# A change to a kernel

A Trainium2 kernel in raw Bass. Each change is traced through the code before it is run; then its result is given, and at the end why.

## The inputs

From the reference program:

~~~python
kernel_name = 'mk_adaln_d1_jaxref_r8_563a82'
_drawn_inputs = setup_inputs
def setup_inputs(seed: int=0):
    np.random.seed(seed)
    _w = jnp.asarray
    def _L0_attn_setup():
        import jax, jax.numpy as jnp
        import numpy as np
        D_HEAD = 64
        MASK_FILL = -1000000.0
        key = jax.random.key(seed)
        ks = jax.random.split(key, 5)
        batch, seq, d_model, n_heads, d_head = (4, 256, 128, 16, D_HEAD)
        bound_qkv = float(np.sqrt(6.0 / (d_model + n_heads * d_head)))
        bound_out = float(np.sqrt(6.0 / (d_head + n_heads * d_model)))
        return {'resid': jax.random.normal(ks[0], (batch, seq, d_model), dtype=jnp.float32), 'W_Q': jax.random.uniform(ks[1], (d_model, n_heads, d_head), jnp.float32, -bound_qkv, bound_qkv), 'W_K': jax.random.uniform(ks[2], (d_model, n_heads, d_head), jnp.float32, -bound_qkv, bound_qkv), 'W_V': jax.random.uniform(ks[3], (d_model, n_heads, d_head), jnp.float32, -bound_qkv, bound_qkv), 'W_out': jax.random.uniform(ks[4], (d_head, n_heads, d_model), jnp.float32, -bound_out, bound_out), 'b_out': jnp.zeros((d_model,), dtype=jnp.float32)}
    _L0_attn_in = _L0_attn_setup()
    def _L0_ffn_setup():
        import jax, jax.numpy as jnp
        import numpy as np
        from jax import lax
        D = 128
        H = 512
        E = 8
        TOPK = 2
        key = jax.random.key(seed)
        ks = jax.random.split(key, 7)
        s = 0.02
        return {'x': jax.random.normal(ks[0], (2, 256, D), dtype=jnp.float32), 'W1': jax.random.normal(ks[1], (E, D, H), dtype=jnp.float32) * s, 'b1': jnp.zeros((E, H), dtype=jnp.float32), 'W2': jax.random.normal(ks[2], (E, H, D), dtype=jnp.float32) * s, 'b2': jnp.zeros((E, D), dtype=jnp.float32), 'Wr': jax.random.normal(ks[3], (D, E), dtype=jnp.float32) * s, 'br': jnp.zeros((E,), dtype=jnp.float32)}
    _L0_ffn_in = _L0_ffn_setup()
    _L0_c = _w((lambda *s: np.random.randn(*s).astype(np.float32) * 0.05)(16, 128))
    _L0_wmod = _w((lambda *s: np.random.randn(*s).astype(np.float32) * 0.05)(128, 6 * 128) * 128 ** (-0.5))
    _d = {'L0_attn_resid': _L0_attn_in['resid'], 'L0_attn_W_Q': _L0_attn_in['W_Q'], 'L0_attn_W_K': _L0_attn_in['W_K'], 'L0_attn_W_V': _L0_attn_in['W_V'], 'L0_attn_W_out': _L0_attn_in['W_out'], 'L0_attn_b_out': _L0_attn_in['b_out'], 'L0_ffn_W1': _L0_ffn_in['W1'], 'L0_ffn_b1': _L0_ffn_in['b1'], 'L0_ffn_W2': _L0_ffn_in['W2'], 'L0_ffn_b2': _L0_ffn_in['b2'], 'L0_ffn_Wr': _L0_ffn_in['Wr'], 'L0_ffn_br': _L0_ffn_in['br'], 'L0_c': _L0_c, 'L0_wmod': _L0_wmod}
    _x0 = _d['L0_attn_resid']
    _d['L0_attn_resid'] = jax.random.normal(jax.random.fold_in(jax.random.key(seed), 1), (16, 512, 128), dtype=_x0.dtype)
    del _x0
    return _d
def setup_inputs(seed=0):
    import zlib
    import numpy as np
    out = dict(_drawn_inputs(seed))
    spreads = {'L0_attn_b_out': (0.0, 0.338),
     'L0_ffn_b1': (0.0, 0.8),
     'L0_ffn_b2': (0.0, 0.487),
     'L0_ffn_br': (0.0, 0.46)}
    factors = {'L0_attn_W_Q': 8.0,
     'L0_attn_W_K': 8.0,
     'L0_attn_W_V': 4.134,
     'L0_attn_W_out': 4.081,
     'L0_ffn_W1': 5.97,
     'L0_ffn_W2': 5.39,
     'L0_ffn_Wr': 3.655}
    for name, (base, spread) in spreads.items():
        noise = np.random.default_rng([zlib.crc32(name.encode()), seed]).standard_normal(out[name].shape)
        drawn = base * np.exp(spread * noise) if base else spread * noise
        out[name] = jnp.asarray(drawn.astype(out[name].dtype))
    for name, factor in factors.items():
        out[name] = (out[name] * factor).astype(out[name].dtype)
    return out
~~~

## The kernel

This version passes the check below. Parts that the changes do not touch are left out, as marked.

~~~python
from contextlib import ExitStack
import concourse.bass as bass
from concourse import mybir
F32 = mybir.dt.float32
F32R = mybir.dt.float32r
ALU = mybir.AluOpType
ACT = mybir.ActivationFunctionType
AX = mybir.AxisListType
ds = bass.ds
P = 128
EPS = 1e-5
NEG = -1e30
# ... lines 13 to 20 left out
V_CHUNKS_FIRST = [[], [0, 1, 2, 3], [4], [5], [6], [7], [], [8]]
def chunks(p, first, last):
    now = (V_CHUNKS_FIRST if first else V_CHUNKS)[p]
    return [] if last and p == 7 else now
# ... lines 25 to 31 stand in the diff
def ahead_before(e):
    return sum(len(AHEAD[i]) for i in range(e))
def adaln_moe_kernel(nc, resid, W_Q, W_K, W_V, W_out, b_out, W1, b1, W2, b2, Wr, br, c_in, wmod, out):
    B, S, D = resid.shape
    NH, DH = W_Q.shape[1], W_Q.shape[2]
    E, _, H = W1.shape
    NT = S // P
    NP = NH // 2
    HC = H // P
    QK = NH * DH
    SCALE = float(DH) ** -0.5
    assert D == P and S == 512 and DH == 64 and NP == 8 and E == 8 and HC == 4 and B >= 4
    with ExitStack() as ctx:
        def sb(name, shape, dt=F32, at=ctx):
            return at.enter_context(nc.sbuf_tensor(name, shape, dt))
        def sem(name):
            return ctx.enter_context(nc.semaphore(name))
        banks = ctx.enter_context(nc.psum_tensor("banks", [P, 8, 512], F32))
        z_bank, q_bank, k_bank = banks[:, 0, :], banks[:, 1, :], banks[:, 2, :]
        s_banks = [banks[:, 2 + i, :] for i in range(4)]
        o_bank, spare, g_bank = banks[:, 3, :], banks[:, 6, :], banks[:, 7, :]
        V_BANK = [spare, o_bank]
        S_BANK = [s_banks[0:2], s_banks[2:4], [spare, g_bank]]
        T_PAIR, T_PAIR_END = [6, 0, 4], [0, 4, 6]
        T_PLACE = [2, 3, 1]
        x_all = sb("x_all", [P, B * NT, D])
        ident = sb("ident", [P, P])
        mod_cols = sb("mod_cols", [P, 6, B])
# ... lines 60 to 70 left out
        xn = sb("xn", [P, NT, D])
        hf = sb("hf", [P, S])
        def pair(per, b, p):
            return per * NP * b + per * p
        def wait_alone(engine, semaphore, count):
            engine.wait_ge(semaphore, count)
            engine.nop(nofuse=True)
# ... lines 78 to 102 left out
        def turned(u, first_bank):
            two = banks[:, first_bank:first_bank + 2, :]
            if u < 2:
                return (probs_T[:, u, 0:1024].rearrange("p (j a s) -> p j a s", a=2, s=DH),
# ... lines 107 to 112 stand in the diff
            return before(*before(b, p))
        def three_before(b, p):
            return before(*two_before(b, p))
        def after(b, p):
            return (b, p + 1) if p < NP - 1 else (b + 1, 0)
        x_in = sem("x_in")
        with ExitStack() as pa:
# ... lines 120 to 130 left out
            attn_T = sa("attn_T", [P, S])
# ... lines 132 to 137 left out
        with ExitStack() as pb:
# ... lines 139 to 191 left out
            Y_LAST = [banks[:, 5, 0:2 * P], banks[:, 0, 0:2 * P]]
            hT_bank, wT_bank, out_bank = banks[:, 6, :], banks[:, 6, :], banks[:, 7, :]
# ... lines 194 to 212 left out
            r_stat, r_mv, r_eps, r_rstd, r_xn = (sem(f"r_{n}") for n in ("stat", "mv", "eps", "rstd", "xn"))
            r_T_ps, r_full, r_hi, r_lo = (sem(f"r_{n}") for n in ("T_ps", "full", "hi", "lo"))
# ... lines 215 to 249 left out
            z_ps = sem("z_ps")
            v_ps = sem("v_ps")
            lnT_ps = sem("lnT_ps")
            o_ps = sem("o_ps")
            oT_ps = sem("oT_ps")
# ... lines 255 to 261 left out
            o_half = sem("o_half")
# ... lines 263 to 265 left out
            t_dve = sem("t_dve")
            s_masked = sem("s_masked")
# ... lines 268 to 271 left out
            ln_xn = sem("ln_xn")
            h_rest = sem("h_rest")
            o_gated = sem("o_gated")
            x_mid = sem("x_mid")
# ... lines 276 to 278 left out
            with nc.Block() as block:
                @block.sync
                def _(sp):
# ... lines 282 to 329 left out
                    for half in range(2):
                        sp.wait_ge(y_out, B + half)
                        sp.dma_start(out[B - 1, half * 2 * P:(half + 1) * 2 * P].rearrange("(t p) d -> p t d", p=P),
                                     y_result[:, 2 * half:2 * half + 2, :]).then_inc(stored, 16)
                    sp.wait_ge(stored, 16 * (B + 1))
                @block.gpsimd
                def _(pool):
# ... lines 337 to 342 left out
                    pool.memset(ident[:, :], 0.0).then_inc(pool_zero, 1)
# ... lines 344 to 354 left out
                    for half in range(2):
                        pool.dma_start(raw_wo[half * DH:(half + 1) * DH, :].rearrange("p (n d) -> p n d", n=NP),
                                       wo_v[half]).then_inc(load_w[3], 16)
# ... lines 358 to 361 left out
                    def router_inv_std(b):
                        wait_alone(pool, r_mv, NT * b + NT)
                        pool.tensor_scalar(var_eps[:, :], meanvar[:, :, 1], EPS, 1.0, ALU.add, ALU.mult).then_inc(r_eps, 1)
# ... lines 365 to 368 left out
                    def add_expert(b, e):
# ... lines 370 to 372 left out
                        pool.tensor_tensor(acc[:, :], acc[:, :], y_w[:, :], ALU.add).then_inc(y_summed, 1)
                    def body(b, first, last):
                        for p in range(NP):
# ... lines 376 to 379 left out
                            wait_alone(pool, rden, pair(1, b, p) + 1)
# ... lines 381 to 388 left out
                    def experts(b, first, last):
# ... lines 390 to 393 left out
                        if first:
                            pool.wait_ge(oT_ps, B)
# ... lines 396 to 399 left out
                def _(pe):
# ... lines 401 to 405 left out
                    def project_q(b, p):
                        pe.wait_ge(h_rest, b + 1)
                        if not isinstance(b, int) or b > 0 or p > 0:
                            pe.wait_ge(q_lo, pair(1, b, p))
                        cols = slice(p * P, (p + 1) * P)
                        split_product(q_bank, (wq[0][:, cols], wq[1][:, cols]), h_cols).then_inc(qk_ps, 1)
                    def project_k(b, p):
                        if not isinstance(b, int) or b > 0 or p > 0:
# ... lines 414 to 424 stand in the diff
                            pe.wait_ge(k_lo, pair(1, b, p) + 1)
                        if young and not begin:
                            pe.wait_ge(s_masked, (2, 6, 8)[u])
                        if not young and u > 0:
                            pe.wait_ge(t_dve, pair(2, b, p) - (3, 2)[u - 1])
                        for r in UNITS[u]:
                            n = (r + 1) * P
                            at = ROW_IN_BANK[r]
                            rows = slice(r * P, (r + 1) * P)
                            for q, k, start, stop in ((q_hi2, k_hi2, True, False), (q_lo2, k_hi2, False, False),
                                                      (q_hi2, k_lo2, False, True)):
                                for h in range(2):
                                    own = slice(h * DH, (h + 1) * DH)
                                    mm = pe.matmul(S_BANK[u][h][:, at:at + n], q[own, p % 2, rows],
                                                   k[own, p % 2, 0:n], start=start, stop=stop)
                        mm.then_inc(s_ps, 1)
                    T_HEAD = [(0, r) for r in range(4)] + [(1, r) for r in range(1, 4)] + [(3, 3)]
                    T_UNITS = [[(h, c, r, j * DH) for j, (c, r) in enumerate(T_HEAD)] for h in range(2)]
                    T_UNITS.append([(h, 2, r, (2 * h + r - 2) * DH) for h in range(2) for r in (2, 3)])
                    def transposes(b, p, u, first_bank):
                        for h, c, r, at in T_UNITS[u]:
                            src = ROW_AT[r] + c * P
                            for half in range(2):
                                own = slice(half * DH, (half + 1) * DH)
                                mm = pe.transpose(banks[:, first_bank + half, at:at + DH],
                                                  probs[own, p % 2, h, src:src + P], ident[own, own])
                        mm.then_inc(t_ps, 1)
                    def weigh_values(b, p, bank=z_bank):
                        pe.wait_ge(t_dve, pair(2, b, p) + 2)
                        pe.wait_ge(t_act, pair(1, b, p) + 1)
                        pe.wait_ge(v_done, 8 * b + 4 + 4 * (p // 4))
                        for c in range(NT):
                            for h in range(2):
                                n = S - c * P
                                hc = (2 * p + h) * DH
                                mm = pe.matmul(bank[h * DH:(h + 1) * DH, c * P:S], v_sb[:, c, hc:hc + DH],
                                               probs_T[:, h, KEY_AT[c]:KEY_AT[c] + n], start=(c == 0), stop=(c == NT - 1))
                        mm.then_inc(z_ps, 1)
                    def values(b, p, n, i):
                        t, half = i % 4, (i // 4) % 2
                        if i == 8:
                            pe.wait_ge(h_rest, b + 2)
                        pe.wait_ge(s_masked, pair(8, b, p) + (7, 2)[n])
                        toks, cols = slice(t * P, (t + 1) * P), slice(half * 512, half * 512 + 512)
                        split_product(V_BANK[n], (h_hi[:, toks], h_lo[:, toks]),
                                      (wv[0][:, cols], wv[1][:, cols])).then_inc(v_ps, 1)
                    def project_out(b, half, masked, part=range(4), bank=o_bank):
                        pe.wait_ge(z_done, pair(1, b, 4 * half + 4))
                        pe.wait_ge(s_masked, masked)
                        for i in part:
                            p, begin, end = 4 * half + i, i == 0, i == 3
                            pe.matmul(bank, wo[0][:, p, :], z_hi[:, p, :], start=begin, stop=False)
                            pe.matmul(bank, wo[1][:, p, :], z_hi[:, p, :], start=False, stop=False)
# ... lines 478 to 490 stand in the diff
                            mm = pe.transpose(bank[:, t * P:(t + 1) * P], xn[:, t, :], ident[:, :])
                        mm.then_inc(r_T_ps, 1)
                    def router_products(b):
                        pe.wait_ge(r_full, b + 1)
                        for t in range(NT):
                            mm = pe.matmul(logit_T_bank[32 * t:32 * t + E, :], wr_sb[:, :], hf[:, t * P:(t + 1) * P],
                                           start=True, stop=True)
                        mm.then_inc(logit_T_ps, 1)
                    def router_turn(b):
                        pe.wait_ge(logit_T_ok, b)
                        pe.transpose(banks[:, 7, P:2 * P], logits_T[:, :], ident[:, :]).then_inc(r_logit_ps, 1)
                    def router_logits(b, bank):
                        pe.wait_ge(r_full, b + 1)
                        for t in range(NT):
                            mm = pe.matmul(bank[:, t * E:(t + 1) * E], hf[:, t * P:(t + 1) * P],
                                           wr_sb[:, :], start=True, stop=True)
                        mm.then_inc(r_logit_ps, 1)
                    def weights_T(b, bank=wT_bank):
                        pe.wait_ge(r_w, b + 1)
                        pe.transpose(bank[0:NT * E, 0:P], w_now[:, :, :].rearrange("p t e -> p (t e)"), ident[:, :])\
                            .then_inc(r_wT_ps, 1)
                    def first_chunk(b, e, c, begin):
                        if not begin:
                            pe.wait_ge(hid, HC * expert(b, e - 1) + c + 1)
                        cols = slice(c * P, (c + 1) * P)
                        pe.matmul(banks[:, c, :], w1_hi[:, e, cols], h_hi[:, :], start=True, stop=False)
                        pe.matmul(banks[:, c, :], w1_lo[:, e, cols], h_hi[:, :], start=False, stop=False)
                        pe.matmul(banks[:, c, :], w1_hi[:, e, cols], h_lo[:, :], start=False, stop=True)\
# ... lines 519 to 524 left out
                    def second_layer(b, e, young):
                        y_bank = y_banks[e % 2]
                        if not young:
                            pe.wait_ge(y_weighted, expert(b, e) - 1)
                        for c in range(HC):
# ... lines 530 to 533 left out
                            mm = pe.matmul(y_bank, w2_hi[:, e, c, :], lo, start=False, stop=(c == HC - 1))
                        mm.then_inc(y_ps, 1)
                    def sum_T(b):
                        pe.wait_ge(y_gated, b + 1)
                        for t in range(NT):
                            mm = pe.transpose(out_bank[:, t * P:(t + 1) * P], acc_gated[:, t * P:(t + 1) * P],
                                              ident[:, :])
                        mm.then_inc(out_ps, 1)
                    def body(b, first, last):
                        for p in range(NP):
                            begin, young = first and p == 0, first and p < 2
                            has_next = not (last and p == NP - 1)
                            prev, prev2, nxt = before(b, p), two_before(b, p), after(b, p)
                            done = pair(8, b, p)
                            now = chunks(p, first, last)
                            put = chunk_banks(p, first, last)
                            if p > 0 and 1 in chunk_banks(p - 1, first, last):
                                pe.wait_ge(v_done, 8 * b + chunks(p - 1, first, last)[-1] + 1)
                            if p == 0 and not first:
# ... lines 553 to 567 stand in the diff
                            scores(b, p, 2, begin, young)
                            if not young:
                                weigh_values(*prev2)
                            if begin:
# ... lines 572 to 574 left out
                            if begin:
                                pe.wait_ge(w_split, 2)
                            if has_next:
                                pe.wait_ge(s_masked, done + 1)
# ... lines 579 to 582 left out
                                pe.wait_ge(w_split, 4)
                            for n, i in enumerate(now):
                                if n > 1:
                                    pe.wait_ge(v_done, 8 * b + now[n - 2] + 1)
# ... lines 587 to 600 stand in the diff
                                pe.wait_ge(s_masked, done + 1)
                                router_logits(0, k_bank)
# ... lines 603 to 608 stand in the diff
                                    pe.wait_ge(v_done, 8 * b + now[len(put) - 1 - put[::-1].index(0)] + 1)
                                wait_alone(pe, s_masked, done + 8)
                                transposes(*prev, 0, T_PAIR[0])
                                if not young:
                                    pe.wait_ge(z_done, pair(1, *prev))
                                if has_next:
                                    pe.wait_ge(q_lo, pair(1, *nxt) + 1)
                                pe.nop(nofuse=True)
                                transposes(*prev, 1, T_PAIR[1])
                    def keep_busy(n):
                        for _ in range(n):
                            pe.matmul(spare[:, 0:P], ident[:, :], mask_w[:, 384:512], start=True, stop=True)
                    pe.wait_ge(pool_const, 3)
                    pe.wait_ge(load_c, 16)
                    pe.transpose(g_bank[:, 0:B], c_rows, ident[0:B, 0:B]).then_inc(c_ps, 1)
                    def modulation(bank, js):
                        for j in js:
                            mm = pe.matmul(bank[:, j * B:(j + 1) * B], wmod_sb[:, j * D:(j + 1) * D], silu_c,
                                           start=True, stop=True)
                        mm.then_inc(mod_ps, 1)
# ... lines 629 to 631 left out
                    modulation(s_banks[0], (0, 1))
                    modulation(s_banks[1], (2, 3))
                    for t in range(NT):
                        pe.wait_ge(ln_xn, t + 1)
                        mm = pe.transpose(s_banks[3][:, t * P:(t + 1) * P], xn[:, t, :], ident[:, :])
                    mm.then_inc(lnT_ps, 1)
                    modulation(s_banks[1], (4, 5))
# ... lines 639 to 651 left out
                    pe.transpose(g_bank[:, 64:64 + E], b2_rows, ident[0:E, 0:E]).then_inc(b_ps, 1)
                    keep_busy(8)
                    end = B - 1
# ... lines 655 to 663 left out
                    wait_alone(pe, p_norm, pair(8, end, NP))
# ... lines 665 to 667 left out
                    wait_alone(pe, z_done, pair(1, end, NP - 1))
                    transposes(end, NP - 1, 1, T_PAIR_END[1])
                    pe.wait_ge(o_half, B)
                    first_chunk(0, 0, 3, True)
                    weigh_values(end, NP - 1, banks[:, 6, :])
                    weights_T(0, s_banks[2])
# ... lines 674 to 676 left out
                    project_out(end, 1, pair(8, end, NP), bank=s_banks[3])
                    first_chunk(0, 1, 2, False)
                    first_chunk(0, 1, 3, False)
                    def experts(b, first, last):
                        for e in range(E):
# ... lines 682 to 685 left out
                            if first and e == 4:
                                norm_T(b + 1)
# ... lines 688 to 691 left out
                            if first and e == 2:
                                pe.wait_ge(x_mid, B)
                            if first and e > 0:
                                wait_split(pe, 2, e - 1)
                            if e > 0:
                                second_layer(b, e - 1, first and e < 3)
# ... lines 698 to 704 stand in the diff
                                norm_T(b + 1)
                            if not first and not last and e == 4:
                                pe.wait_ge(y_out, b)
                                router_products(b + 1)
# ... lines 709 to 716 left out
                    for half in range(2):
                        cols = slice(half * 2 * P, (half + 1) * 2 * P)
                        for c in range(HC):
                            if half == 0:
                                pe.wait_ge(hid_lo_ok, HC * expert(B - 1, E - 1) + c + 1)
                            hi, lo = hid_hi[:, (E - 1) % 2, c, cols], hid_lo[:, (E - 1) % 2, c, cols]
                            pe.matmul(Y_LAST[half], w2_hi[:, E - 1, c, :], hi, start=(c == 0), stop=False)
                            pe.matmul(Y_LAST[half], w2_lo[:, E - 1, c, :], hi, start=False, stop=False)
                            mm = pe.matmul(Y_LAST[half], w2_hi[:, E - 1, c, :], lo, start=False, stop=(c == HC - 1))
                        mm.then_inc(y_ps, 1)
                    for t in range(NT):
                        if t % 2 == 0:
                            pe.wait_ge(half_gated, t // 2 + 2)
                        mm = pe.transpose(banks[:, 6 + t // 2, t % 2 * P:(t % 2 + 1) * P], acc_gated[:, t * P:(t + 1) * P],
                                          ident[:, :])
                        if t % 2 == 1:
# ... lines 733 to 743 stand in the diff
                        if reused:
                            act.wait_ge(s_ps, pair(3, b, p) - 3)
                        act.activation(q_hi2[:, p % 2, :], q_bank, ACT.Copy).then_inc(q_hi, 1)
                    def round_k(b, p):
                        act.wait_ge(qk_ps, pair(2, b, p) + 2)
                        act.activation(k_hi2[:, p % 2, :], k_bank, ACT.Copy).then_inc(k_hi, 1)
                    def evac_T(b, p, begin, first_bank=T_PAIR[1]):
                        act.wait_ge(t_ps, pair(3, b, p) + T_PLACE[1])
                        if not begin:
                            act.wait_ge(z_ps, pair(1, b, p))
                        act.activation(*turned(1, first_bank), ACT.Copy).then_inc(t_act, 1)
                    def exponentials(b, p, h, u, rows=None):
                        for i, r in enumerate(UNITS[u]):
                            if rows is not None and r not in rows:
                                continue
                            at, n, col = ROW_AT[r], (r + 1) * P, 4 * h + r
                            act.wait_ge(s_masked, pair(8, b, p) + masked_at(h, u) + i + 1)
                            part = probs[:, p % 2, h, at:at + n]
                            act.activation(part, part, ACT.Exp, bias=neg_max[:, p % 2, col:col + 1], scale=-1.0,
                                           accum_out=denom[:, p % 2, col:col + 1]).then_inc(p_exp, 1)
                    def round_h(b):
                        act.wait_ge(h_full, b + 1)
                        if not isinstance(b, int) or b > 0:
                            act.wait_ge(qk_ps, pair(2, b, 0))
                        act.activation(h_hi[:, :], hf[:, :], ACT.Copy).then_inc(h_rounded, 1)
                    def round_z(b, p, bank=z_bank):
                        act.wait_ge(z_ps, pair(1, b, p) + 1)
                        act.activation(z_hi[:, p, :], bank, ACT.Copy).then_inc(z_rounded, 1)
                    def half_out(b):
                        act.wait_ge(o_ps, 2 * b + 1)
                        if not isinstance(b, int) or b > 0:
                            act.wait_ge(o_gated, b)
                        act.activation(o_part[:, :], o_bank, ACT.Identity, bias=bo_gated[:, ds(b, 1)],
                                       scale=gate_cols[:, 0, ds(b, 1)]).then_inc(o_half, 1)
                    def values_out(b, n, i):
                        cols = slice((i // 4) % 2 * 512, (i // 4) % 2 * 512 + 512)
                        act.wait_ge(v_ps, 8 * b + i + 1)
                        act.activation(v_sb[:, i % 4, cols], V_BANK[n], ACT.Copy).then_inc(v_done, 1)
                    def round_weights(i):
                        (hi, lo), raw, load = flat_w[i], (raw_w + [raw_wo])[i], load_w[i]
                        begin = P if i < 2 else 0
                        act.wait_ge(load, 32 if i == 3 else 16)
                        act.activation(hi[:, begin:QK], raw[:, begin:QK], ACT.Copy).then_inc(w_rounded, 1)
                    def round_first(i):
                        (hi, lo), raw = flat_w[i], raw_w[i]
                        act.wait_ge(load_first[i], 16)
                        act.activation(hi[:, 0:P], raw[:, 0:P], ACT.Copy).then_inc(first_rounded, 1)
                    act.wait_ge(c_ok, 1)
                    act.activation(e_c, c_cols, ACT.Exp, scale=-1.0).then_inc(exp_c, 1)
# ... lines 793 to 812 stand in the diff
                        act.activation(logits_T[:, :], logit_T_bank, ACT.Copy).then_inc(logit_T_ok, 1)
                    def logit_exp(b):
                        act.wait_ge(r_shift, b + 1)
                        act.activation(expd[:, :, :], shifted[:, :, :], ACT.Exp).then_inc(r_exp, 1)
                    def router_round_h(b):
# ... lines 818 to 822 left out
                        act.activation(h_hi[:, :], hf[:, :], ACT.Copy).then_inc(r_hi, 1)
                    def weights_out(b, bank=wT_bank):
# ... lines 825 to 827 left out
                        act.activation(w_T[:, :], bank[0:NT * E, 0:P], ACT.Copy).then_inc(r_wT, 1)
                    def gate_sum(b):
# ... lines 830 to 832 left out
                        act.activation(acc_gated[:, :], acc[:, :], ACT.Identity,
                                       scale=gate_cols[:, 1, ds(b, 1)]).then_inc(y_gated, 1)
# ... lines 835 to 837 left out
                    def hidden_chunk(b, e, c, young):
                        act.wait_ge(hid_ps, HC * expert(b, e) + c + 1)
                        if not young:
                            act.wait_ge(hid_lo_ok, HC * expert(b, e - 2) + c + 1)
                        act.activation(hidden[:, e % 2, c, :], banks[:, c, :], ACT.Gelu,
                                       bias=b1_cols[:, e * HC + c:e * HC + c + 1]).then_inc(hid, 1)
# ... lines 844 to 853 left out
                    def front(b, p, first, last):
                        begin = first and p == 0
                        has_next = not (last and p == NP - 1)
                        prev, nxt = before(b, p), after(b, p)
# ... lines 858 to 860 left out
                        if begin:
# ... lines 862 to 867 left out
                        if has_next and not begin:
                            round_q(*nxt, True)
                        exponentials(b, p, 1, 1, [0])
                        if has_next and not begin:
# ... lines 872 to 879 left out
                    def rear(b, p, first, last):
                        begin = first and p == 0
                        prev = before(b, p)
                        now = chunks(p, first, last)
                        put = chunk_banks(p, first, last)
# ... lines 885 to 893 stand in the diff
                        if p == 6 and last:
                            router_round_h(0)
                        exponentials(b, p, 1, 2)
                        if not begin:
                            evac_T(*prev, first and p == 1)
                        if begin:
# ... lines 900 to 906 left out
                    round_z(B - 1, NP - 2, banks[:, 4, :])
# ... lines 908 to 911 left out
                    evac_T(B - 1, NP - 1, False, T_PAIR_END[1])
                    hidden_chunk(0, 0, 2, True)
                    round_w(1, 7)
                    round_z(B - 1, NP - 1, banks[:, 6, :])
                    weights_out(0, s_banks[2])
# ... lines 917 to 921 left out
                    def experts(b, first, last):
                        for e in range(E):
                            young = first and e < 2
# ... lines 925 to 961 left out
                def _(dve):
# ... lines 963 to 970 left out
                    def ln_apply(b, tiles=range(NT)):
                        dve.wait_ge(ln_rstd, b + 1)
                        if not isinstance(b, int) or b > 0:
                            dve.wait_ge(lnT_ps, b)
                        for t in tiles:
                            dve.tensor_scalar(xn[:, t, :], x_all[:, ds(b * NT + t, 1), :].rearrange("p a d -> p (a d)"),
                                              meanvar[:, t, 0:1], rstd[:, t:t + 1], ALU.subtract, ALU.mult)\
                                .then_inc(ln_xn, 1)
                    def rest_h(b):
                        dve.wait_ge(h_rounded, b + 1)
                        dve.tensor_tensor(h_lo[:, :], hf[:, :], h_hi[:, :].bitcast(F32), ALU.subtract).then_inc(h_rest, 1)
                    def rest_q(b, p):
                        dve.wait_ge(q_hi, pair(1, b, p) + 1)
                        dve.tensor_tensor(q_lo2[:, p % 2, :], q_bank, q_hi2[:, p % 2, :].bitcast(F32),
                                          ALU.subtract).then_inc(q_lo, 1)
                    def rest_k(b, p):
                        dve.wait_ge(k_hi, pair(1, b, p) + 1)
                        dve.tensor_tensor(k_lo2[:, p % 2, :], k_bank, k_hi2[:, p % 2, :].bitcast(F32),
                                          ALU.subtract).then_inc(k_lo, 1)
                    def evac_T(b, p, u, begin, first_bank):
                        dve.wait_ge(t_ps, pair(3, b, p) + T_PLACE[u])
                        if not begin:
                            dve.wait_ge(z_ps, pair(1, b, p))
                        dve.tensor_copy(*turned(u, first_bank)).then_inc(t_dve, 1)
                    def mask_and_max(b, p, h, u):
                        wait_alone(dve, s_ps, pair(3, b, p) + u + 1)
                        for r in UNITS[u]:
                            at, n, col = ROW_AT[r], (r + 1) * P, ROW_IN_BANK[r]
                            dve.tensor_tensor_reduce(out=probs[:, p % 2, h, at:at + n],
                                                     in0=S_BANK[u][h][:, col:col + n],
                                                     in1=mask_w[:, 512 - n:512], scale=-SCALE, scalar=BIG,
                                                     op0=ALU.add, op1=ALU.min,
                                                     accum_out=neg_max[:, p % 2, 4 * h + r:4 * h + r + 1])\
                                .then_inc(s_masked, 1)
                    def invert_sums(b, p):
                        dve.wait_ge(p_exp, pair(8, b, p) + 8)
                        dve.reciprocal(rdenom[:, p % 2, :], denom[:, p % 2, :]).then_inc(rden, 1)
                    def rest_z(b, p, bank=z_bank):
                        dve.wait_ge(z_rounded, pair(1, b, p) + 1)
                        dve.tensor_tensor(z_lo[:, p, :], bank, z_hi[:, p, :].bitcast(F32), ALU.subtract)\
                            .then_inc(z_done, 1)
                    def gate_attention(b, bank=o_bank):
                        dve.wait_ge(o_ps, 2 * b + 2)
                        dve.wait_ge(o_half, b + 1)
                        if not isinstance(b, int) or b > 0:
# ... lines 1016 to 1026 stand in the diff
                        ins.then_inc(dve_chain, 1)
                        dve.wait_ge(dve_chain, done[0])
                    def link_alone(ins):
                        done[0] += 1
                        ins.then_inc(dve_chain, 1)
                        wait_alone(dve, dve_chain, done[0])
                    def split_weights(i):
                        (hi, lo), raw = flat_w[i], (raw_w + [raw_wo])[i]
                        begin = P if i < 2 else 0
                        dve.wait_ge(w_rounded, i + 1)
                        dve.tensor_tensor(lo[:, begin:QK], raw[:, begin:QK], hi[:, begin:QK].bitcast(F32), ALU.subtract)\
# ... lines 1038 to 1043 left out
                    def gate(g):
                        raw, sign, mag = mod_cols[:, (2, 5)[g], :], g_sign[g], g_mag[g]
# ... lines 1046 to 1064 left out
                    dve.tensor_scalar(mod_cols[:, 1, :], mod_cols[:, 1, :], 1.0, None, ALU.add).then_inc(mod_ok, 1)
# ... lines 1066 to 1085 left out
                    def norm_stats(b):
                        links[0] = 0
                        if isinstance(b, int) and b == 0:
                            dve.wait_ge(x_mid, 1)
# ... lines 1090 to 1094 left out
                    def norm_rows(b, tiles=range(NT)):
                        dve.wait_ge(r_rstd, b + 1)
                        if isinstance(b, int) and b == 0:
                            dve.wait_ge(lnT_ps, B)
                        for t in tiles:
                            dve.tensor_scalar(xn[:, t, :], tile_of(x_all, b, t), meanvar[:, t, 0:1], rstd[:, t:t + 1],
                                              ALU.subtract, ALU.mult).then_inc(r_xn, 1)
# ... lines 1102 to 1127 left out
                    def rest_chunk(b, e, c, young):
                        hi, full = hid_hi[:, e % 2, c, :], hidden[:, e % 2, c, :]
# ... lines 1130 to 1134 left out
                        else:
                            own_before = 2 * expert(b, e) - ahead_before(e if in_first else E)
                            own = [i for i in (2, 3) if not (in_first and i in AHEAD[e])].index(c) + 1
                            dve.wait_ge(hid, HC * expert(b, e) + c + 1)
                            if not young:
                                dve.wait_ge(y_ps, expert(b, e - 1))
                            dve.tensor_copy(hi, full).then_inc(hid_hi_dve, 1)
                            dve.wait_ge(hid_hi_dve, own_before + own)
                        dve.tensor_tensor(hid_lo[:, e % 2, c, :], full, hi.bitcast(F32), ALU.subtract)\
                            .then_inc(hid_lo_ok, 1)
                    def weigh_expert(b, e, begin):
                        dve.wait_ge(y_ps, expert(b, e) + 1)
                        dve.wait_ge(w_laid[e], 16 * (b + 1))
                        if e == 0 and not begin:
# ... lines 1149 to 1151 left out
                        dve.scalar_tensor_tensor(out=acc[:, :] if e == 0 else y_w[:, :], in0=y_banks[e % 2],
                                                 scalar=b2_cols[:, e:e + 1], in1=w_rows[:, e, :],
                                                 op0=ALU.add, op1=ALU.mult).then_inc(y_weighted, 1)
                    def finish(b, begin):
                        dve.wait_ge(out_ps, b + 1)
                        if not begin:
                            dve.wait_ge(stored, 16 * b)
                        dve.tensor_tensor(y_result[:, :, :], out_bank.rearrange("p (t d) -> p t d", t=NT),
# ... lines 1160 to 1169 stand in the diff
                            rest_k(*nxt)
                        mask_and_max(b, p, 1, 1)
                        mask_and_max(b, p, 0, 2)
                        mask_and_max(b, p, 1, 2)
                    def rear(b, p, first, last):
                        begin, early = first and p == 0, first and p < 2
                        prev, nxt = before(b, p), after(b, p)
# ... lines 1177 to 1187 left out
                        if has_next and not begin:
# ... lines 1189 to 1198 left out
                            router_rest_h(0)
                        if first and p in (2, 5):
                            gate(p // 3)
                        if first and p == 5:
# ... lines 1203 to 1212 stand in the diff
                    invert_sums(end, NP - 1)
                    choose(0, k_bank[:, 0:NT * E].rearrange("p (t e) -> p t e", t=NT))
                    split_expert(1, 2)
                    rest_z(end, NP - 2, banks[:, 4, :])
                    split_expert(1, 3)
                    evac_T(end, NP - 1, 2, False, T_PAIR_END[2])
                    evac_T(end, NP - 1, 0, False, T_PAIR_END[0])
# ... lines 1220 to 1222 left out
                    rest_z(end, NP - 1, banks[:, 6, :])
# ... lines 1224 to 1227 left out
                    gate_attention(end, s_banks[3])
                    def experts(b, first, last):
                        for e in range(E):
                            young = first and e < 2
# ... lines 1232 to 1235 left out
                            for c in range(HC):
                                if e == 7 and c == 1 and not first and not last:
                                    router_rest_h(b + 1)
                                if first and e == 1 and c == 2:
                                    add_attention(end, s_banks[3])
                                if not (first and e == 0):
                                    rest_chunk(b, e, c, young)
# ... lines 1243 to 1259 left out
                    dve.scalar_tensor_tensor(out=acc_gated[:, :], in0=y_w[:, :], scalar=gate_cols[:, 1, B - 1:B],
                                             in1=acc_gated[:, :], op0=ALU.mult, op1=ALU.add).then_inc(half_gated, 1)
                    dve.wait_ge(w_laid[E - 1], 16 * B)
                    dve.wait_ge(half_gated, 1)
                    for half in range(2):
                        cols = slice(half * 2 * P, (half + 1) * 2 * P)
                        dve.wait_ge(y_ps, expert(B - 1, E - 1) + half + 1)
                        dve.scalar_tensor_tensor(out=acc[:, cols], in0=Y_LAST[half],
                                                 scalar=b2_cols[:, E - 1:E], in1=w_rows[:, E - 1, cols],
                                                 op0=ALU.add, op1=ALU.mult).then_inc(half_weighed, 1)
                        dve.wait_ge(half_weighed, half + 1)
                        dve.scalar_tensor_tensor(out=acc_gated[:, cols], in0=acc[:, cols], scalar=gate_cols[:, 1, B - 1:B],
                                                 in1=acc_gated[:, cols], op0=ALU.mult, op1=ALU.add).then_inc(half_gated, 1)
                    dve.wait_ge(stored, 16 * (B - 1))
                    for half in range(2):
                        dve.wait_ge(out_ps, B + half)
# ... lines 1276 to 1297 left out
~~~

## The check

Each version is built for the chip and then run in the instruction-level simulator with its race detector on. The run must end, and the outputs must be finite and agree with the reference within bounds. A version can fail by a data race, a semaphore race, a deadlock, NaN or inf, wrong values, a read of memory that it has not written, or a refusal by the build. The simulator fills memory that was never written with NaN and refuses most reads of bytes that still belong to an earlier tile.

## Change 1, to the kernel above

~~~diff
--- before.py
+++ after.py
@@ -25,7 +25,7 @@
 KEY_AT = {0: 0, 1: 512, 3: 896, 2: 1024}
 def chunk_banks(p, first, last):
     n = len(chunks(p, first, last))
-    return [1] if n == 1 and p not in (4, 5) else [i % 2 for i in range(n)]
+    return [1] if n == 1 else [i % 2 for i in range(n)]
 def masked_at(h, u):
     return (h, 2 + 2 * h, 6 + h)[u]
 AHEAD = [[], [2, 3], [2, 3], [2, 3], [2, 3], [2], [], [2]]
@@ -107,6 +107,9 @@
                         two.rearrange("p a (j s) -> p j a s", s=DH))
             return (probs_T[:, :, 1024:1280].rearrange("p h (r a s) -> p h r a s", a=2, s=DH),
                     two[:, :, 0:256].rearrange("p a (h r s) -> p h r a s", h=2, s=DH))
+        side = banks[:, 4:6, 256:512].rearrange("p a (t s) -> p t a s", s=DH)
+        def in_halves(x):
+            return x.rearrange("p (t a s) -> p t a s", a=2, s=DH)
         def before(b, p):
             return (b, p - 1) if p > 0 else (b - 1, NP - 1)
         def two_before(b, p):
@@ -414,11 +417,15 @@
                             pe.wait_ge(k_lo, pair(1, b, p))
                         cols = slice(p * P, (p + 1) * P)
                         split_product(k_bank, (wk[0][:, cols], wk[1][:, cols]), h_cols).then_inc(qk_ps, 1)
+                    def turn_beside(tiles):
+                        for t, tile in enumerate(tiles):
+                            for half in range(2):
+                                own = slice(half * DH, (half + 1) * DH)
+                                mm = pe.transpose(side[:, t, half, :], tile[own, :], ident[own, own])
+                        return mm
                     def h_transposes(b):
-                        pe.wait_ge(ln_xn, NT * b + NT)
-                        for t in range(NT):
-                            mm = pe.transpose(o_bank[:, t * P:(t + 1) * P], xn[:, t, :], ident[:, :])
-                        mm.then_inc(lnT_ps, 1)
+                        wait_alone(pe, ln_xn, NT * b + NT)
+                        turn_beside([xn[:, t, :] for t in range(NT)]).then_inc(lnT_ps, 1)
                     def scores(b, p, u, begin, young):
                         if u == 0:
                             pe.wait_ge(q_lo, pair(1, b, p) + 1)
@@ -478,13 +485,17 @@
                             mm = pe.matmul(bank, wo[0][:, p, :], z_lo[:, p, :], start=False, stop=end)
                         if end:
                             mm.then_inc(o_ps, 1)
-                    def attention_T(b, masked, bank=o_bank):
+                    def attention_T_beside(b):
+                        wait_alone(pe, o_gated, b + 1)
+                        turn_beside([attn_T[:, t * P:(t + 1) * P] for t in range(NT)]).then_inc(oT_ps, 1)
+                    def attention_T(b, bank):
                         pe.wait_ge(o_gated, b + 1)
-                        if masked is not None:
-                            pe.wait_ge(s_masked, masked)
                         for t in range(NT):
                             mm = pe.transpose(bank[:, t * P:(t + 1) * P], attn_T[:, t * P:(t + 1) * P], ident[:, :])
                         mm.then_inc(oT_ps, 1)
+                    def norm_T_beside(b):
+                        wait_alone(pe, r_xn, NT * b + NT)
+                        turn_beside([xn[:, t, :] for t in range(NT)]).then_inc(r_T_ps, 1)
                     def norm_T(b, bank=hT_bank):
                         pe.wait_ge(r_xn, NT * b + NT)
                         for t in range(NT):
@@ -553,15 +564,15 @@
                                 pe.wait_ge(v_done, 8 * b + 1)
                             if p == 3 and not first:
                                 pe.wait_ge(o_gated, b)
+                            if p == 7 and not last:
+                                pe.wait_ge(o_half, b + 1)
+                            scores(b, p, 0, begin, young)
                             if p == 5 and not first:
                                 pe.wait_ge(x_mid, b)
                             if p == 6 and not last:
                                 pe.wait_ge(h_full, b + 2)
                             if p == 6 and last:
                                 pe.wait_ge(r_full, 1)
-                            if p == 7 and not last:
-                                pe.wait_ge(o_half, b + 1)
-                            scores(b, p, 0, begin, young)
                             scores(b, p, 1, begin, young)
                             if begin:
                                 pe.wait_ge(b_ok, 1)
@@ -587,14 +598,6 @@
                                 values(b, p, put[n], i)
                             if p == 2 and not first:
                                 project_out(b - 1, 1, done + 2)
-                            if p == 4 and not first:
-                                attention_T(b - 1, done + 2)
-                            if p == 5 and not last:
-                                pe.wait_ge(s_masked, done + 2)
-                                h_transposes(b + 1)
-                            if p == 5 and last:
-                                pe.wait_ge(s_masked, done + 2)
-                                norm_T(0, o_bank)
                             if p == 6 and not last:
                                 project_out(b, 0, done + 2)
                             if p == 7 and last:
@@ -603,6 +606,12 @@
                                 project_out(b, 0, done + 2, range(2))
                             if not begin:
                                 pe.wait_ge(s_masked, done + 6)
+                                if p == 4 and not first:
+                                    attention_T_beside(b - 1)
+                                if p == 5 and not last:
+                                    h_transposes(b + 1)
+                                if p == 5 and last:
+                                    norm_T_beside(0)
                                 wait_alone(pe, p_norm, pair(8, *prev) + 8)
                                 transposes(*prev, 2, T_PAIR[2])
                                 if 0 in put:
@@ -698,7 +707,7 @@
                             elif not first:
                                 second_layer(b - 1, E - 1, False)
                             if first and e == 1:
-                                attention_T(end, None, s_banks[3])
+                                attention_T(end, s_banks[3])
                             if not first and e == 3:
                                 sum_T(b - 1)
                             if not first and not last and e == 3:
@@ -733,11 +742,11 @@
                             mm.then_inc(out_ps, 1)
                 @block.scalar
                 def _(act):
-                    def h_evac(b, bank=o_bank):
+                    def h_evac(b, full, turned_h):
                         act.wait_ge(lnT_ps, b + 1)
                         if not isinstance(b, int) or b > 0:
                             act.wait_ge(h_rest, b)
-                        act.activation(hf[:, :], bank, ACT.Identity, bias=mod_cols[:, 0, ds(b, 1)],
+                        act.activation(full, turned_h, ACT.Identity, bias=mod_cols[:, 0, ds(b, 1)],
                                        scale=mod_cols[:, 1, ds(b, 1)]).then_inc(h_full, 1)
                     def round_q(b, p, reused):
                         act.wait_ge(qk_ps, pair(2, b, p) + 1)
@@ -793,20 +802,20 @@
                     round_first(0)
                     round_first(1)
                     act.wait_ge(mod_ok, 1)
-                    h_evac(0, s_banks[3])
+                    h_evac(0, hf[:, :], s_banks[3])
                     round_h(0)
                     round_weights(0)
                     round_q(0, 0, False)
                     round_k(0, 0)
                     round_weights(1)
                     round_weights(2)
-                    def router_h_evac(b, bank=hT_bank):
+                    def router_h_evac(b, full=hf[:, :], turned_h=hT_bank):
                         act.wait_ge(r_T_ps, b + 1)
                         if not isinstance(b, int) or b > 0:
                             act.wait_ge(r_lo, b)
                         else:
                             act.wait_ge(h_rest, B)
-                        act.activation(hf[:, :], bank, ACT.Identity, bias=mod_cols[:, 3, ds(b, 1)],
+                        act.activation(full, turned_h, ACT.Identity, bias=mod_cols[:, 3, ds(b, 1)],
                                        scale=mod_cols[:, 4, ds(b, 1)]).then_inc(r_full, 1)
                     def logits_out(b):
                         act.wait_ge(logit_T_ps, b)
@@ -885,9 +894,11 @@
                         for n, i in zip(put[1:], now[1:]):
                             values_out(b, n, i)
                         if p == 5 and not last:
-                            h_evac(b + 1)
+                            act.wait_ge(t_dve, pair(2, *prev) + 1)
+                            h_evac(b + 1, in_halves(hf[:, :]), side)
                         if p == 5 and last:
-                            router_h_evac(0, o_bank)
+                            act.wait_ge(t_dve, pair(2, *prev) + 1)
+                            router_h_evac(0, in_halves(hf[:, :]), side)
                         if p == 6 and not last:
                             round_h(b + 1)
                             half_out(b)
@@ -1016,11 +1027,14 @@
                             dve.wait_ge(oT_ps, b)
                         dve.scalar_tensor_tensor(out=attn_T[:, :], in0=bank, scalar=gate_cols[:, 0, ds(b, 1)],
                                                  in1=o_part[:, :], op0=ALU.mult, op1=ALU.add).then_inc(o_gated, 1)
-                    def add_attention(b, bank=o_bank):
+                    def add_attention(b, bank=None):
                         dve.wait_ge(oT_ps, b + 1)
                         xs = x_all[:, ds(b * NT, NT), :]
-                        dve.tensor_tensor(xs, bank.rearrange("p (t d) -> p t d", t=NT), xs, ALU.add)\
-                            .then_inc(x_mid, 1)
+                        if bank is None:
+                            xs, turned_o = xs.rearrange("p t (a s) -> p t a s", s=DH), side
+                        else:
+                            turned_o = bank.rearrange("p (t d) -> p t d", t=NT)
+                        dve.tensor_tensor(xs, turned_o, xs, ALU.add).then_inc(x_mid, 1)
                     done = [0]
                     def link(ins):
                         done[0] += 1
@@ -1160,10 +1174,10 @@
                                           x_all[:, ds(b * NT, NT), :], ALU.add).then_inc(y_out, 1)
                     def front(b, p, first, last):
                         begin, nxt = first and p == 0, after(b, p)
+                        if not begin:
+                            invert_sums(*before(b, p))
                         mask_and_max(b, p, 0, 0)
                         mask_and_max(b, p, 1, 0)
-                        if not begin:
-                            invert_sums(*before(b, p))
                         mask_and_max(b, p, 0, 1)
                         if begin:
                             rest_q(*nxt)
@@ -1203,10 +1217,11 @@
                             gate_bias()
                         if p == 2 and not first:
                             gate_attention(b - 1)
+                        if not begin:
+                            evac_T(*prev, 2, first and p == 1, T_PAIR[2])
                         if p == 4 and not first:
                             add_attention(b - 1)
                         if not begin:
-                            evac_T(*prev, 2, first and p == 1, T_PAIR[2])
                             evac_T(*prev, 0, first and p == 1, T_PAIR[0])
                     batches_from_middle(dve, front, rear, 6)
                     end = B - 1
~~~

### Trace

1. The hunks, in order.
- `chunk_banks`: a single chunk at p = 4, 5 now goes to `V_BANK[1]` = `o_bank` (bank 3) instead of `spare` (bank 6).
- New view `side` = banks 4 and 5, columns 256:512, shape [P, 4, 2, 64]; new `in_halves`.
- PE: `turn_beside` writes `side` by 64-row transposes; `h_transposes` uses it; `attention_T_beside` and `norm_T_beside` are new; `attention_T` loses `masked`.
- PE body: the waits on `x_mid`, `h_full`, `r_full` move behind `scores(b, p, 0)`.
- PE body: the three transposes into `o_bank` go, with their waits `s_masked >= done + 2`; the `side` versions follow `s_masked >= done + 6`.
- ACT: `h_evac` and `router_h_evac` take both operands; at p = 5 they read `side` after `t_dve >= pair(2, *prev) + 1`.
- DVE: `add_attention` reads `side` by default; `invert_sums` moves to the head of `front`; `evac_T(*prev, 2)` moves ahead of `add_attention`.

2. Layout and legality. `side[:, t, half, :]` is bank 4 + half, columns 256 + 64t to 320 + 64t, on 128 partitions. `tile[own, :]` is [64, 128], with `ident[own, own]` starting on the same partition. For `xn[:, t, :]` the rows are tokens 128t + 64·half + s. `in_halves(hf)` puts (t, a, s) at column 128t + 64a + s, which matches. For `attn_T` the rows are d = 64·half + s, and `xs` splits d as (a s), which matches. Each reader has one PSUM input with three free dims. The Trainium skill, PSUM — Partial Sum Buffer, warns that different row tiles must not write one bank together. Here half 0 always writes bank 4 and half 1 bank 5, in `turn_beside` and in `transposes(*prev, 2, 4)` alike, so no bank sees two row tiles.

3. Are banks 4 and 5 free when `side` is written? `S_BANK[1]` = banks 4, 5. `masked_at(h, 1)` is 2 and 4, two rows each, so the u = 1 reads are `s_masked` counts done + 3 to done + 6. For b = 1, p = 4, done = 64 + 32 = 96, and the wait is for 102. `wait_alone` follows it before the first transpose. That wait covers both DVE reads. `transposes(*prev, 2, 4)` writes columns (2h + r − 2)·64, so 0:256, disjoint from `side`. A transpose clears bits but no data, and no accumulation group is open there.

4. Do the readers of `side` collide with PE or each other? PE order at p = 4, 5: `turn_beside`, then `transposes(*prev, 2, 4)`. ACT at b = 0, p = 5 has prev = (0, 4) and waits `t_dve >= 9`. `evac_T` runs twice per pair, u = 2 first, so count 9 is the copy of unit 2 of pair 4. That copy waited `t_ps >= 12 + T_PLACE[2]` = 13, the increment of that transposes call. So ACT reads after PE's writes and after DVE's read of banks 4 and 5. On DVE, `add_attention` follows that same `evac_T` wait and waits `oT_ps >= b + 1` itself, so PE has finished both writes.

5. Next PE write to banks 4 and 5: `scores(b, p + 1, 1)`. At p = 5 it follows `x_mid >= b`, which covers `add_attention(b − 1)`. At p = 6 it follows `h_full >= b + 2`, or `r_full >= 1` for b = 15. These cover the ACT reads. For b = 0, p = 4 has no `side` write. `scores(b, p, 0)` now runs ahead of these waits and writes banks 2 and 3, which those readers have left.

6. Bank 3 with the new value chunks. With first, b = 0: p = 4 has chunk [6] and p = 5 has chunk [7], both with put = [1]. `values(..., n = 1)` waits `s_masked >= done + 2`, the DVE read of bank 3 (u = 0, h = 1). ACT's `values_out` reads it after `v_ps`. The next write is `scores(b, p + 1, 0)`, behind `if p > 0 and 1 in chunk_banks(p - 1, ...)`: `v_done >= 8b + chunk + 1`, so 7 at p = 5 and 8 at p = 6. That line calls the changed function and now fires. `if 0 in put` no longer fires, and bank 6 no longer holds a chunk. `V_CHUNKS` and the ACT line for `put[0]` are left out.

7. Does the earlier values matmul overwrite `h_hi` order or `v_sb` order? `values` writes only PSUM, and `values_out` keeps its place on ACT. `h_hi` is rewritten by `round_h(b + 1)` at p = 6, in program order after `values_out` of p = 5 has waited on `v_ps`, and that order is kept by the change.

8. Moved `invert_sums(prev)`. It waits `p_exp >= pair(8, prev) + 8`. Those exponentials need `s_masked` of prev only, which DVE has issued earlier. Can ACT be held before the last of them? In `rear` at p = 5, ACT waits `t_dve >= 9` ahead of `exponentials(b, 5, 1, 2)`. DVE gives count 9 in its own `rear` of p = 5, before `front` of p = 6, where `invert_sums(0, 5)` stands. That copy needs `t_ps >= 13`, which needs `s_masked >= 46`, `ln_xn >= 8` and `p_norm >= 40`. `p_norm` of pair 4 follows `rden >= 5`, given at the head of `front` p = 5 from exponentials of p = 4. None of these waits on ACT's `rear` of p = 5 past `values_out`. The neighbouring `mask_and_max` writes parity p % 2 of `probs` and `neg_max`; `invert_sums` touches `denom` and `rdenom` at the other parity.

9. Waits of the PE calls now placed later. `attention_T_beside(b − 1)` needs `o_gated >= b`, already awaited at p = 3. `gate_attention(b)` at the next batch's p = 2 waits `oT_ps >= b`, given a batch earlier, which protects `attn_T`. `h_transposes(b + 1)` needs `ln_xn >= 4b + 8`, and `norm_T_beside(0)` needs `r_xn >= 4`. The calls of `ln_apply` and `norm_rows` are left out. The earlier code waited for the same counts earlier in PE's p = 5, ahead of `transposes(*prev, 2)`, so DVE delivers them without `t_ps` of that trip. `norm_rows(0)` waits `lnT_ps >= 16`, given at b = 14, p = 5. Counts per batch of `lnT_ps`, `oT_ps`, `r_T_ps`, `t_dve` are unchanged.

10. `hf` is written by `h_evac(b + 1)` after `h_rest >= b + 1`, over all 512 columns through `in_halves`. It is read by `round_h` after `h_full >= b + 2`. `x_all` tiles of batch 0 are updated at b = 1, p = 4, and `x_mid` counts as before.

11. Weighing. The printed lines give correct layouts, an ordering wait for each new access, and no cycle. The riskiest new access is ACT's read of `side` while DVE and PE use columns 0:256 of the same banks. It is closed by `act.wait_ge(t_dve, pair(2, *prev) + 1)` before it and `pe.wait_ge(h_full, b + 2)` after it. The remaining doubt lies in the loop lines left out. The version is forecast to pass.

Verdict before the run: it passes the check (chance of passing: 80 in 100).

### Result

The version passed the check. It also gave the right result on a Trainium2 chip.

## Why change 1 passed

A near version failed with a data race:

~~~text
PsumBankConflict: PSUM bank conflict (core 0): DVE READ(banks) and the earlier PE WRITE(banks) both use PSUM bank 4, partitions 0-31, and nothing orders them: the earlier instruction is PE instruction #448 and engine DVE is only synchronized with PE instructions through #441.
Prior Instruction I-1281 :  PE Matmult out=[dt.float32@banks_set+2496:[[4096, 128], [1, 64]]] in=[dt.float32@ident_set:[[128, 64], [1, 64]], dt.float32@xn_set+384:[[512, 64], [1, 128]]] start_tensor_calc=True stop_tensor_calc=True is_transpose=True tile_size=(64, 128) tile_position=(0, 0) 
[cut]
~~~

From that version to this one:

~~~diff
--- before.py
+++ after.py
@@ -607,6 +607,4 @@
                             if not begin:
                                 pe.wait_ge(s_masked, done + 6)
-                                wait_alone(pe, p_norm, pair(8, *prev) + 8)
-                                transposes(*prev, 2, T_PAIR[2])
                                 if p == 4 and not first:
                                     attention_T_beside(b - 1)
@@ -615,4 +613,6 @@
                                 if p == 5 and last:
                                     norm_T_beside(0)
+                                wait_alone(pe, p_norm, pair(8, *prev) + 8)
+                                transposes(*prev, 2, T_PAIR[2])
                                 if 0 in put:
                                     pe.wait_ge(v_done, 8 * b + now[len(put) - 1 - put[::-1].index(0)] + 1)
@@ -895,6 +895,8 @@
                             values_out(b, n, i)
                         if p == 5 and not last:
+                            act.wait_ge(t_dve, pair(2, *prev) + 1)
                             h_evac(b + 1, in_halves(hf[:, :]), side)
                         if p == 5 and last:
+                            act.wait_ge(t_dve, pair(2, *prev) + 1)
                             router_h_evac(0, in_halves(hf[:, :]), side)
                         if p == 6 and not last:
~~~

The new view `side` (banks 4 and 5, columns 256:512) shares its banks with `transposes(*prev, 2, T_PAIR[2])`, which writes columns 0:256 there. The Trainium skill, PSUM — Partial Sum Buffer, states the rule: two engines must be kept apart per bank and quadrant, even on different columns.

In the near version the `side` transposes came after `transposes(*prev, 2, T_PAIR[2])`. DVE's `evac_T` for u = 2 waits on `t_ps`, which that call increments, and on a `z_ps` count that PE gives earlier in the same trip, so its read of bank 4 was unordered against PE's later writes. The message names such a write: I-1281, a 64-column transpose of `xn` at offset 2496, bank 4, column 448, t = 3. The reader's line is cut from the message, but the numbers fit that `evac_T`: t = 3, half 0 is the seventh transpose of `turn_beside`, and #448 lies seven instructions after #441, the last one that DVE is synchronized with.

This version issues the `side` transposes first. The Trainium skill, TensorE: Matmul & The Clock Gate, says matmuls complete in program order, so the `t_ps` increment covers them.

`act.wait_ge(t_dve, pair(2, *prev) + 1)` keeps ACT's read of `side` behind DVE's read of the same banks, reads against reads included; dropping only that wait is not run. The chip run also gave the right result.

The trace in hindsight. Step 4 decided it, with the PE order and the `t_dve >= 9` and `t_ps >= 13` counts. It did not state that DVE's `evac_T` read is covered against the `side` writes by that order, which is the pair the near version broke.

Step 8 stands in "touches `denom` and `rdenom` at the other parity", since `before(b, p)` has the other parity from p, and no count of the trace differs.

Steps 6, 7, 8 and 9 rested on left-out lines: `V_CHUNKS`, ACT's `put[0]` call, the `p_norm` increments, the calls of `ln_apply` and `norm_rows`. The pass settles those doubts.

To carry over. When new PE writes are packed into spare columns of a PSUM bank that another engine evacuates, check that they are issued before the matmul whose increment the evacuator waits on, or behind a wait for the evacuator's read. Check also that each new reader is ordered with the other engine's read of that bank, by a wait on one side or the other.
